# A change to a kernel

A Trainium2 kernel in raw Bass. Each change is traced through the code before it is run; then its result is given, and at the end why.

## The inputs

The reference program's inputs, by name, type and shape:

~~~text
x: float32 [6250, 64]
src: int32 [206250]
dst: int32 [206250]
edge_attr_16: float32 [206250, 16]
edge_attr_32: float32 [206250, 32]
edge_attr_64: float32 [206250, 64]
edge_type_8: int32 [206250]
L0_gnn_q1_w: float32 [64, 64]
L0_gnn_q1_b: float32 [64]
L0_gnn_k1_w: float32 [64, 64]
L0_gnn_k1_b: float32 [64]
L0_gnn_v1_w: float32 [64, 64]
L0_gnn_v1_b: float32 [64]
L0_gnn_e1_w: float32 [32, 64]
L0_gnn_s1_w: float32 [64, 64]
L0_gnn_s1_b: float32 [64]
L0_gnn_q2_w: float32 [64, 64]
L0_gnn_q2_b: float32 [64]
L0_gnn_k2_w: float32 [64, 64]
L0_gnn_k2_b: float32 [64]
L0_gnn_v2_w: float32 [64, 64]
L0_gnn_v2_b: float32 [64]
L0_gnn_e2_w: float32 [32, 64]
L0_gnn_s2_w: float32 [64, 64]
L0_gnn_s2_b: float32 [64]
L0_gnn_skip_w: float32 [128, 64]
L0_gnn_skip_b: float32 [64]
L1_gnn_basis: float32 [3, 4, 64, 64]
L1_gnn_comp: float32 [3, 8, 4]
L1_gnn_root: float32 [3, 64, 64]
L1_gnn_bias: float32 [3, 64]
L2_gnn_W1: float32 [64, 128]
L2_gnn_b1: float32 [128]
L2_gnn_ln_g: float32 [128]
L2_gnn_ln_b: float32 [128]
L2_gnn_W2: float32 [128, 64]
L2_gnn_b2: float32 [64]
L2_gnn_eps: float32 [1]
L3_gnn_W_l: float32 [64, 64]
L3_gnn_b_l: float32 [64]
L3_gnn_W_r: float32 [64, 64]
L3_gnn_W_e: float32 [16, 64]
L3_gnn_b_e: float32 [64]
~~~

## The kernel

This version passes the check below. Parts that the changes do not touch are left out, as marked.

~~~python
from contextlib import ExitStack, contextmanager
import concourse.bass as bass
from concourse import mybir
F32 = mybir.dt.float32
BF16 = mybir.dt.bfloat16
I32 = mybir.dt.int32
ALU = mybir.AluOpType
ACT = mybir.ActivationFunctionType
AX = mybir.AxisListType
P = 128
D = 64
N = 6250
# ... lines 13 to 18 stand in the diff
NT = 50
NROWS = NT * P
CHUNKS = 16
CW = 404
NCOLS = CHUNKS * CW
RELS = 8
BASES = 4
LAYERS = 3
COPIES = 4
# ... lines 28 to 30 left out
assert NROWS >= N + 1 + P and NCOLS >= N + P
WIDTHS = [
# ... lines 33 to 39 left out
    ("ident", 128), ("iota", 128), ("below", 128), ("lane", 1), ("trash", 1),
# ... lines 41 to 46 left out
    _at += _w
WTOTAL = _at
class Buffers:
    def __init__(self, nc, ctx):
        def sb(name, shape, dt):
            return ctx.enter_context(nc.sbuf_tensor(name, shape, dt))
# ... lines 53 to 59 stand in the diff
        self.src_ids = sb("src_ids", [P, T + SLOTS], I32)
        self.rel_ids = sb("rel_ids", [P, T + SLOTS], I32)
        self.dst_off = sb("dst_off", [P, T], F32)
        self.rel_wt = sb("rel_wt", [P, T], F32)
# ... lines 64 to 69 stand in the diff
        self.hot = sb("hot", [P, 4, P], F32)
        self.bcast_w = sb("bcast_w", [2, P], BF16)
        self.psum = ctx.enter_context(nc.psum_tensor("psum", [P, 8, 512], F32))
    def w(self, name, rows=P):
        a, n = WCOL[name]
        return self.weights[0:rows, a:a + n]
    def ident(self, n=P):
        a = WCOL["ident"][0]
        return self.weights[0:n, a:a + n]
@contextmanager
def stage(nc):
    before = nc.snapshot_sems()
    with ExitStack() as ctx:
# ... lines 83 to 88 stand in the diff
    return columns.rearrange("p (i u) -> p u i", u=SLOTS)
def load_inputs(nc, b, io):
    with stage(nc) as ctx:
        loaded, chain, folded, kept = sems(nc, ctx, "in_loaded", "in_chain", "in_folded", "in_kept")
        basis = b.acc[0:D, 0:LAYERS * BASES * D].rearrange("c (l b h) -> c l b h", l=LAYERS, b=BASES)
        comp = b.acc[0:D, LAYERS * BASES * D:LAYERS * BASES * D + LAYERS * RELS * BASES]
        block = ctx.enter_context(nc.Block())
        @block.sync
        def _(sp):
            sp.dma_start(b.weights[:, :], io["weights"]).then_inc(loaded, 16)
            sp.dma_start(b.acc[0:D, 0:LAYERS * BASES * D], io["basis"]).then_inc(loaded, 16)
# ... lines 100 to 104 left out
            sp.dma_start(b.window[:, :], io["window"]).then_inc(loaded, 16)
# ... lines 106 to 113 left out
        def _(dve):
            done = [0]
            def link(ins):
                done[0] += 1
                ins.then_inc(chain, 1)
                dve.wait_ge(chain, done[0])
            dve.wait_ge(loaded, 128)
            for l in range(LAYERS):
                for r in range(RELS):
                    out = b.rel_w[:, (l * RELS + r) * D:(l * RELS + r + 1) * D]
                    for k in range(BASES):
                        at = (l * RELS + r) * BASES + k
                        if k == 0:
                            link(dve.tensor_scalar(out, basis[:, l, k, :], comp[:, at:at + 1], None, ALU.mult))
# ... lines 128 to 133 stand in the diff
            dve.memset(b.bcast_w[0:2, :], 1.0).then_inc(kept, 1)
            dve.wait_ge(kept, 2)
            dve.memset(b.bcast_w[0:1, :], float(P)).then_inc(kept, 1)
            dve.wait_ge(folded, 2)
            for n in (1, 2):
                a = WCOL[f"qq{n}"][0] + D
                dve.tensor_copy(b.weights[0:65, a:a + 32], b.psum[0:65, n, 0:32]).then_inc(kept, 1)
            dve.wait_ge(kept, 5)
def turn_view(buffer, n):
    return buffer[0:TURNS, n * ROW:(n + 1) * ROW]
def carry_rows(pe, b, cols, n, carry_ready, carry_turned, k):
    pe.wait_ge(carry_ready, 2 * k + 1)
    for j in range(2):
        ins = pe.transpose(b.psum[0:n, 4 + j, 0:TURNS], cols[0:TURNS, j, 0:n], b.ident(TURNS))
    ins.then_inc(carry_turned, 1)
    pe.wait_ge(carry_ready, 2 * k + 2)
    pe.transpose(b.psum[0:TURNS, 7, 0:n], b.hot[0:n, 2, 0:TURNS], b.ident(n)).then_inc(carry_turned, 1)
# ... lines 151 to 166 left out
def lanes_from_turns(pe, b, source, ready, count, turned):
    pe.wait_ge(ready, count)
    for u in range(SLOTS):
        ins = pe.transpose(b.psum[:, u // 4, (u % 4) * P:(u % 4) * P + TURNS],
# ... lines 171 to 176 left out
def edge_tables(nc, b, io, rows_dram):
    with stage(nc) as ctx:
        loaded, chain, ready, turned, carry_ready, carry_turned, stored = sems(
# ... lines 180 to 188 left out
        this = b.node_b[0:TURNS, ROW:2 * ROW]
        ahead = b.node_b[0:TURNS, 2 * ROW:3 * ROW]
        behind = b.query[0:TURNS, 2 * ROW + 4:3 * ROW + 4]
        total = b.edge_t[0:TURNS, :]
# ... lines 193 to 219 left out
            def link(ins):
                done[0] += 1
                ins.then_inc(chain, 1)
                dve.wait_ge(chain, done[0])
# ... lines 224 to 280 left out
def node_rows(nc, b, source, weights, ncols, rows, table):
    with stage(nc) as ctx:
        staged, made, copied, gate = sems(nc, ctx, "nr_staged", "nr_made", "nr_copied", "nr_gate")
# ... lines 284 to 317 left out
        def _(sp):
            for u in range(NODE_SLOTS):
                sp.sem_inc(stored[u], 16)
            with sp.Fori(0, turns) as i:
                for u in range(NODE_SLOTS):
                    n = i * NODE_SLOTS + u
                    sp.wait_ge(copied, NODE_SLOTS + n + 1)
# ... lines 325 to 328 left out
def node_query(nc, b, source, weights):
    with stage(nc) as ctx:
        made, copied, gate = sems(nc, ctx, "nq_made", "nq_copied", "nq_gate")
        block = ctx.enter_context(nc.Block())
        @block.tensor
        def _(pe):
            with pe.Fori(0, CHUNKS // 2) as i:
                for u in range(2):
                    pe.wait_ge(copied, 2 * i + u + 1)
                    pe.sem_inc(gate, 1)
                    pe.matmul(b.psum[0:96, u, 0:CW], lhsT=weights,
                              rhs=source[0:D + 1, bass.ds((2 * i + u) * CW, CW)],
                              start=True, stop=True).then_inc(made, 1)
        @block.scalar
        def _(act):
            act.sem_inc(copied, 2)
            with act.Fori(0, CHUNKS // 2) as i:
                for u in range(2):
                    act.wait_ge(made, 2 * i + u + 1)
                    act.sem_inc(gate, 1)
                    act.copy(b.query[0:96, bass.ds((2 * i + u) * CW, CW)],
# ... lines 350 to 424 stand in the diff
        @block.scalar
# ... lines 426 to 435 stand in the diff
            for h in range(2):
# ... lines 437 to 457 stand in the diff
            nc, ctx, "sm_loaded", "sm_chain", "sm_turned", "sm_ready", "sm_carry_ready", "sm_carry_turned",
            "sm_shifted", "sm_raised")
        dst = b.query[0:TURNS, 0:ROW + 2].bitcast(I32)
        by_turn = b.query[0:TURNS, ROW + 2:2 * ROW + 2]
        ahead = b.query[0:TURNS, 2 * ROW + 2:3 * ROW + 2]
        onward, back, behind = (turn_view(b.acc, k) for k in range(3))
        cols = b.ring[0:TURNS, 0, 0:4].rearrange("p (w j n) -> p w j n", w=2, j=2)
        carried = b.ring[0:TURNS, 1, 0:2]
# ... lines 466 to 470 left out
        def _(pe):
            for u in range(SLOTS):
                ins = pe.transpose(b.psum[0:TURNS, u // 4, (u % 4) * P:(u % 4 + 1) * P],
                                   by_slot(b.score)[:, u, :], b.ident())
            ins.then_inc(turned, 1)
# ... lines 476 to 483 left out
        def _(dve):
            done = [0]
            def link(ins):
                done[0] += 1
                ins.then_inc(chain, 1)
                dve.wait_ge(chain, done[0])
# ... lines 490 to 494 left out
            dve.wait_ge(turned, 1)
# ... lines 496 to 511 left out
            dve.tensor_tensor(by_turn, by_turn, ahead, ALU.subtract).then_inc(shifted, 1)
            dve.wait_ge(turned, 2)
            copy_lanes(dve, link, b, b.score)
ATTEND, RELATE, AVERAGE = range(3)
SUM_ROWS = {ATTEND: 97, RELATE: 64, AVERAGE: 82}
def sum_edges(nc, b, io, what, source):
    rows = SUM_ROWS[what]
# ... lines 519 to 544 stand in the diff
                with sp.Fori(0, TURNS) as i:
# ... lines 546 to 552 stand in the diff
                                         io["ea32"][:, bass.ds(i * SLOTS + h * HALF, HALF), :]).then_inc(
                                             rows_in[h], 16)
                        else:
                            sp.wait_ge(extra, 2 * (2 * i + h) + 2)
                            sp.dma_start(feats16[:, half, :],
                                         io["ea16"][:, bass.ds(i * SLOTS + h * HALF, HALF), :]).then_inc(
# ... lines 559 to 605 stand in the diff
                dve.memset(b.ring[:, :, one:one + 1], 1.0).then_inc(cleared, 1)
# ... lines 607 to 635 stand in the diff
    rows = top.shape[0]
    with stage(nc) as ctx:
        made, read, gate, step = sems(nc, ctx, "ds_made", "ds_read", "ds_gate", "ds_step")
        t = b.edge_t[0:D, 0:2 * CW].rearrange("p (u n) -> p u n", u=2)
        block = ctx.enter_context(nc.Block())
        @block.tensor
        def _(pe):
            with pe.Fori(0, CHUNKS // 2) as i:
                for u in range(2):
                    at = bass.ds((2 * i + u) * CW, CW)
                    pe.wait_ge(read, 2 * i + u + 1)
                    pe.sem_inc(gate, 1)
# ... lines 648 to 650 left out
                    for k, (w, array, r) in enumerate(beside):
                        ins = pe.matmul(b.psum[0:D, 4 * u + 2, 0:CW], lhsT=w, rhs=array[0:r, at],
                                        start=(k == 0), stop=(k == len(beside) - 1))
                    ins.then_inc(made, 1)
# ... lines 655 to 673 left out
def add_root(nc, b, root, features):
    with stage(nc) as ctx:
        made, read, gate, step = sems(nc, ctx, "ar_made", "ar_read", "ar_gate", "ar_step")
# ... lines 677 to 698 left out
def add_rows(nc, b, parts, relu):
    with stage(nc) as ctx:
        staged, made, added, gate = sems(nc, ctx, "ad_staged", "ad_made", "ad_added", "ad_gate")
# ... lines 702 to 749 left out
def turn_nodes(nc, b, rows, width, turned_to, ones):
    with stage(nc) as ctx:
        staged, made, copied, gate = sems(nc, ctx, "tn_staged", "tn_made", "tn_copied", "tn_gate")
# ... lines 753 to 783 left out
def norm_x(nc, b, out):
    with stage(nc) as ctx:
        chain, asked, rooted, stored = sems(nc, ctx, "nx_chain", "nx_asked", "nx_rooted", "nx_stored")
# ... lines 787 to 793 left out
        def _(dve):
            done = [0]
            def link(ins):
                done[0] += 1
                ins.then_inc(chain, 1)
                dve.wait_ge(chain, done[0])
# ... lines 800 to 809 left out
        def _(sp):
            sp.wait_ge(asked, 2)
            sp.dma_start(out[0:full * P, :].rearrange("(t p) d -> p t d", p=P), x[:, 0:full, :]).then_inc(stored, 16)
            rest = out.shape[0] - full * P
            if rest:
                sp.dma_start(out[full * P:, :], x[0:rest, full, :]).then_inc(stored, 16)
# ... lines 816 to 824 stand in the diff
        feats = sems(nc, ctx, "me_feats0", "me_feats1")
        windows = sems(nc, ctx, "me_windows0", "me_windows1")
        sent = sems(nc, ctx, *[f"me_sent{k}" for k in range(COPIES)])
        big = b.query
        o = [0]
        def take(n):
            o[0] += n
            return big[:, o[0] - n:o[0]]
# ... lines 833 to 859 stand in the diff
                    starts = [sp.value_load(b.window[0:1, bass.ds(i * SLOTS + h * HALF + v, 1)],
# ... lines 861 to 956 stand in the diff
                    dve.wait_ge(ordered, 4 * k + 2)
                    dve.tensor_tensor(trash[:, half], trash[:, half], pick[:, half], ALU.mult).then_inc(ordered, 1)
                    dve.wait_ge(ordered, 4 * k + 3)
                    dve.wait_ge(freed, HALF + i * SLOTS + h * HALF)
                    dve.tensor_tensor(ids[:, half], trash[:, half], src_f[:, half], ALU.add).then_inc(ordered, 1)
                dve.wait_ge(ordered, 8 * i + 8)
        @block.gpsimd
        def _(pool):
            pool.wait_ge(zeroed, 1)
            for c in range(COPIES):
                pool.dma_start(partial[c].rearrange("(p t) d -> p (t d)", p=P),
                               b.acc[:, 0:NT * D]).then_inc(cleared, 16)
# ... lines 969 to 987 stand in the diff
            for c in range(COPIES):
                pool.wait_ge(sent[c], 16 * (SLOTS // COPIES) * TURNS)
def gather_partials(nc, b, partial):
    with stage(nc) as ctx:
        loaded, chain = sems(nc, ctx, "gp_loaded", "gp_chain")
        total = b.acc[:, 0:NT * D]
        parts = [b.query[:, 0:NT * D], b.query[:, NT * D:2 * NT * D],
# ... lines 995 to 997 left out
        def _(sp):
            with sp.Fori(0, NT) as t:
                for k in range(COPIES):
                    sp.dma_start(parts[k][:, bass.ds(t * D, D)],
                                 partial[k][bass.ds(t * P, P), :]).then_inc(loaded, 16)
            sp.wait_ge(loaded, 16 * COPIES * NT)
        @block.vector
        def _(dve):
            done = [0]
            def link(ins):
                done[0] += 1
                ins.then_inc(chain, 1)
                dve.wait_ge(chain, done[0])
            dve.wait_ge(loaded, 16 * COPIES * NT)
# ... lines 1012 to 1017 left out
def widen(nc, b):
    with stage(nc) as ctx:
        staged, made, copied, gate = sems(nc, ctx, "wi_staged", "wi_made", "wi_copied", "wi_gate")
# ... lines 1021 to 1052 left out
        chain, asked, rooted = sems(nc, ctx, "nw_chain", "nw_asked", "nw_rooted")
# ... lines 1054 to 1063 left out
            def link(ins):
                done[0] += 1
                ins.then_inc(chain, 1)
                dve.wait_ge(chain, done[0])
# ... lines 1068 to 1085 left out
    rows_dram = dram("rows_dram", (2, T * 2 * P), BF16)
    partial = [dram(f"partial{k}", (NROWS, D)) for k in range(COPIES)]
# ... lines 1088 to 1091 left out
        for n, source, target in ((1, b.node_a, b.node_b), (2, b.node_b, b.node_a)):
# ... lines 1093 to 1138 left out
    def lane(values, fill, extra=0):
# ... lines 1140 to 1228 left out
~~~

## The check

Each version is built for the chip and then run in the instruction-level simulator with its race detector on. The run must end, and the outputs must be finite and agree with the reference within bounds. A version can fail by a data race, a semaphore race, a deadlock, NaN or inf, wrong values, a read of memory that it has not written, or a refusal by the build. The simulator fills memory that was never written with NaN and refuses most reads of bytes that still belong to an earlier tile. The race detector takes semaphore waits and drains, with what follows from them, as order. Queue order serves between TensorE's matmuls and transposes, except in the row-tile case below; on another engine it does not order a compute instruction's write after an earlier compute instruction's read, whatever the distance. It also counts as data races, when nothing orders them, two engines on one PSUM bank and 32-partition quadrant, reads included; two matmuls from different row tiles of one tiling mode into one bank and quadrant; and two Pool instructions in which different Q7 cores both read or both write the same 16 partitions, the cores being counted from each operand's start partition. A wait on an engine's compute instruction covers its earlier compute instructions. Most reads of SBUF or PSUM bytes last written under another tensor's name are refused, padding included.

## Change 1, to the kernel above

~~~diff
--- before.py
+++ after.py
@@ -13,6 +13,8 @@
 E = 206250
 SLOTS = 16
 HALF = SLOTS // 2
+GROUP = 4
+GROUPS = SLOTS // GROUP
 TURNS = -(-E // (P * SLOTS))
 T = TURNS * SLOTS
 ROW = SLOTS * P
@@ -53,7 +55,7 @@
         self.node_a = sb("node_a", [P, NCOLS], F32)
         self.node_b = sb("node_b", [P, NCOLS], F32)
         self.query = sb("query", [P, NCOLS], F32)
-        self.acc = sb("acc", [P, NCOLS], F32)
+        self.acc = sb("acc", [P, N + GROUP * P + 2], F32)
         self.x = sb("x", [P, NT * D], F32)
         self.weights = sb("weights", [P, WTOTAL], F32)
         self.rel_w = sb("rel_w", [D, LAYERS * RELS * D], F32)
@@ -64,6 +66,8 @@
         self.is_last = sb("is_last", [P, T], F32)
         self.score = sb("score", [P, T], F32)
         self.window = sb("window", [1, T], I32)
+        self.window_gap = sb("window_gap", [1, T], I32)
+        self.ring_hot = sb("ring_hot", [P, 18 * SLOTS], F32)
         self.ring = sb("ring", [P, SLOTS, P], F32)
         self.ids = sb("ids", [P, SLOTS], I32)
         self.edge_t = sb("edge_t", [P, ROW], F32)
@@ -83,6 +87,8 @@
         yield ctx
     nc.clear_and_free_semaphores(nc.allocated_since(before))
     nc.all_engine_barrier()
+def tiles_of(g):
+    return range(g * GROUP, (g + 1) * GROUP)
 def sems(nc, ctx, *names):
     return [nc.alloc_semaphore(name=f"{n}_{nc.next_id()}") for n in names]
 def by_slot(columns):
@@ -128,6 +134,9 @@
                         else:
                             link(dve.scalar_tensor_tensor(out=out, in0=basis[:, l, k, :], scalar=comp[:, at:at + 1],
                                                           in1=out, op0=ALU.mult, op1=ALU.add))
+            starts, gaps = (a[:, :].rearrange("o (n u) -> o n u", u=GROUP) for a in (b.window, b.window_gap))
+            link(dve.tensor_tensor(gaps, starts, starts[:, :, 0:1].broadcast_to([1, T // GROUP, GROUP]),
+                                   ALU.subtract))
             link(dve.scalar_tensor_tensor(out=b.rel_ids[:, :], in0=b.src_ids[:, :], scalar=float(RELS),
                                           in1=b.rel_ids[:, :], op0=ALU.mult, op1=ALU.add))
             dve.memset(b.node_b[64:65, :], 1.0).then_inc(kept, 1)
@@ -350,75 +359,77 @@
                              b.psum[0:96, u, 0:CW]).then_inc(copied, 1)
 def edge_scores(nc, b, io, table, values):
     with stage(nc) as ctx:
-        ids, turned, keyed, scored, picked, gate, offs, cleared = sems(
-            nc, ctx, "sc_ids", "sc_turned", "sc_keyed", "sc_scored", "sc_picked", "sc_gate", "sc_offs",
-            "sc_cleared")
-        got = sems(nc, ctx, *[f"sc_got{u}" for u in range(SLOTS)])
+        ids, turned, keyed, scored, picked, gate, offs, kept = sems(
+            nc, ctx, "sc_ids", "sc_turned", "sc_keyed", "sc_scored", "sc_picked", "sc_gate", "sc_offs", "sc_kept")
+        got = sems(nc, ctx, *[f"sc_got{g}" for g in range(GROUPS)])
         spilled = sems(nc, ctx, "sc_spilled0", "sc_spilled1")
         feats = sems(nc, ctx, "sc_feats0", "sc_feats1")
-        off16 = b.hot[:, 0, 0:2 * SLOTS].rearrange("p (a u) -> p a u", a=2)
-        junk = b.hot[:, 1:3, :]
-        score16 = b.hot[:, 3, 0:SLOTS]
+        off16 = b.hot[:, 0, 0:SLOTS]
+        score16 = b.hot[:, 0, SLOTS:2 * SLOTS]
         block = ctx.enter_context(nc.Block())
         @block.gpsimd
         def _(pool):
             with pool.Fori(0, TURNS) as i:
-                for u in range(SLOTS):
-                    h = u // HALF
-                    if u % HALF == 0:
+                for g in range(GROUPS):
+                    h = g // 2
+                    if g % 2 == 0:
                         pool.wait_ge(ids, 2 * i + h + 1)
                         pool.wait_ge(spilled[h], 16 * i + 16)
-                    pool.wait_ge(turned, i * SLOTS + u + 1)
+                    pool.wait_ge(turned, i * GROUPS + g + 1)
                     pool.sem_inc(gate, 1)
-                    pool.indirect_dma_start(
-                        out=b.ring[:, u, :], out_offset=None, in_=table,
-                        in_offset=bass.IndirectOffsetOnAxis(ap=b.ids[:, u:u + 1], axis=0)).then_inc(got[u], 16)
+                    for u in tiles_of(g):
+                        pool.indirect_dma_start(
+                            out=b.ring[:, u, :], out_offset=None, in_=table,
+                            in_offset=bass.IndirectOffsetOnAxis(ap=b.ids[:, u:u + 1], axis=0)).then_inc(got[g], 16)
         @block.sync
         def _(sp):
             for h in range(2):
                 sp.sem_inc(spilled[h], 16)
             with sp.Fori(0, TURNS) as i:
                 for h in range(2):
-                    sp.wait_ge(scored, i * SLOTS + (h + 1) * HALF)
+                    sp.wait_ge(scored, i * GROUPS + 2 * h + 2)
                     sp.dma_start(b.edge_t[D:D + 32, h * HALF * P:(h + 1) * HALF * P],
                                  io["ea32_t"][:, bass.ds(i * ROW + h * HALF * P, HALF * P)]).then_inc(feats[h], 16)
                 for h in range(2):
-                    for u in range(h * HALF, (h + 1) * HALF):
-                        sp.wait_ge(got[u], 16 * i + 16)
+                    for g in (2 * h, 2 * h + 1):
+                        sp.wait_ge(got[g], 16 * GROUP * (i + 1))
                     sp.dma_start(values[:, bass.ds(i * SLOTS + h * HALF, HALF), :],
                                  b.ring[:, h * HALF:(h + 1) * HALF, D:2 * D]).then_inc(spilled[h], 16)
             for h in range(2):
                 sp.wait_ge(spilled[h], 16 * TURNS + 16)
-        def turn_key(pe, i, u):
-            pe.wait_ge(got[u], 16 * i + 16)
-            pe.wait_ge(keyed, i * SLOTS + u + 1)
+        def turn_keys(pe, i, g):
+            pe.wait_ge(got[g], 16 * GROUP * (i + 1))
+            pe.wait_ge(keyed, i * GROUPS + g + 1)
             pe.sem_inc(gate, 1)
-            pe.transpose(b.psum[0:D, u % 2, 0:P], b.ring[:, u, 0:D], b.ident()).then_inc(turned, 1)
-        def score(pe, i, u, start):
-            pe.wait_ge(keyed, 2 + i * SLOTS + u + 1)
-            if u % HALF == 0:
-                pe.wait_ge(feats[u // HALF], 16 * i + 16)
-            pe.wait_ge(picked, i * SLOTS + u + 1)
+            for u in tiles_of(g):
+                ins = pe.transpose(b.psum[0:D, g % 2, (u % GROUP) * P:(u % GROUP + 1) * P], b.ring[:, u, 0:D],
+                                   b.ident())
+            ins.then_inc(turned, 1)
+        def score(pe, i, g, starts):
+            pe.wait_ge(keyed, 2 + i * GROUPS + g + 1)
+            if g % 2 == 0:
+                pe.wait_ge(feats[g // 2], 16 * i + 16)
+            pe.wait_ge(picked, i * GROUPS + g + 1)
             pe.sem_inc(gate, 1)
-            pe.matmul(b.psum[:, 2 + u % 2, 0:P], lhsT=b.edge_t[0:96, u * P:(u + 1) * P],
-                      rhs=b.query[0:96, bass.ds(start, P)], start=True, stop=True).then_inc(scored, 1)
+            for u in tiles_of(g):
+                ins = pe.matmul(b.psum[:, 2 + g % 2, (u % GROUP) * P:(u % GROUP + 1) * P],
+                                lhsT=b.edge_t[0:96, u * P:(u + 1) * P],
+                                rhs=b.query[0:96, bass.ds(starts[u % GROUP], P)], start=True, stop=True)
+            ins.then_inc(scored, 1)
         def pe_turn(pe, i, last):
-            for h in range(2):
-                starts = [pe.value_load(b.window[0:1, bass.ds(i * SLOTS + h * HALF + v, 1)],
-                                        min_val=0, max_val=N) for v in range(HALF)]
-                for v in range(HALF):
-                    u = h * HALF + v
-                    score(pe, i, u, starts[v])
-                    if u + 2 < SLOTS:
-                        turn_key(pe, i, u + 2)
-                    elif not last:
-                        turn_key(pe, i + 1, u + 2 - SLOTS)
+            for g in range(GROUPS):
+                starts = [pe.value_load(b.window[0:1, bass.ds(i * SLOTS + u, 1)], min_val=0, max_val=N)
+                          for u in tiles_of(g)]
+                if g + 1 < GROUPS:
+                    turn_keys(pe, i, g + 1)
+                elif not last:
+                    turn_keys(pe, i + 1, 0)
+                score(pe, i, g, starts)
         @block.tensor
         def _(pe):
-            pe.sem_inc(turned, SLOTS)
-            pe.sem_inc(scored, SLOTS)
-            turn_key(pe, 0, 0)
-            turn_key(pe, 0, 1)
+            pe.sem_inc(turned, GROUPS)
+            pe.sem_inc(scored, GROUPS)
+            turn_keys(pe, 0, 0)
             with pe.Fori(0, TURNS - 1) as i:
                 pe_turn(pe, i, False)
             pe_turn(pe, TURNS - 1, True)
@@ -426,10 +437,10 @@
         def _(act):
             act.sem_inc(keyed, 2)
             with act.Fori(0, TURNS) as i:
-                for u in range(SLOTS):
-                    act.wait_ge(turned, SLOTS + i * SLOTS + u + 1)
-                    act.wait_ge(scored, i * SLOTS + u + 1)
-                    act.copy(b.edge_t[0:D, u * P:(u + 1) * P], b.psum[0:D, u % 2, 0:P]).then_inc(keyed, 1)
+                for g in range(GROUPS):
+                    act.wait_ge(turned, GROUPS + i * GROUPS + g + 1)
+                    act.wait_ge(scored, i * GROUPS + g + 1)
+                    act.copy(b.edge_t[0:D, g * GROUP * P:(g + 1) * GROUP * P], b.psum[0:D, g % 2, :]).then_inc(keyed, 1)
         @block.vector
         def _(dve):
             dve.sem_inc(picked, 2)
@@ -437,21 +448,23 @@
                 dve.tensor_copy(b.ids[:, h * HALF:(h + 1) * HALF],
                                 b.src_ids[:, h * HALF:(h + 1) * HALF]).then_inc(ids, 1)
             with dve.Fori(0, TURNS) as i:
-                dve.tensor_copy(off16[:, 0, :], b.dst_off[:, bass.ds(i * SLOTS, SLOTS)]).then_inc(offs, 1)
+                dve.tensor_copy(off16, b.dst_off[:, bass.ds(i * SLOTS, SLOTS)]).then_inc(offs, 1)
                 dve.wait_ge(offs, i + 1)
-                for u in range(SLOTS):
-                    dve.wait_ge(scored, SLOTS + i * SLOTS + u + 1)
-                    dve.scalar_tensor_tensor(
-                        out=junk[:, u % 2, :], in0=b.w("iota"), scalar=off16[:, 0, u:u + 1],
-                        in1=b.psum[:, 2 + u % 2, 0:P], op0=ALU.is_equal, op1=ALU.mult,
-                        accum_out=score16[:, u:u + 1]).then_inc(picked, 1)
-                    if u % HALF == HALF - 1:
-                        h = u // HALF
+                for g in range(GROUPS):
+                    dve.wait_ge(scored, GROUPS + i * GROUPS + g + 1)
+                    for u in tiles_of(g):
+                        found = b.psum[:, 2 + g % 2, (u % GROUP) * P:(u % GROUP + 1) * P]
+                        ins = dve.scalar_tensor_tensor(
+                            out=found, in0=b.w("iota"), scalar=off16[:, u:u + 1], in1=found,
+                            op0=ALU.is_equal, op1=ALU.mult, accum_out=score16[:, u:u + 1])
+                    ins.then_inc(picked, 1)
+                    if g % 2 == 1:
+                        h = g // 2
                         dve.tensor_copy(b.ids[:, h * HALF:(h + 1) * HALF],
                                         b.src_ids[:, bass.ds((i + 1) * SLOTS + h * HALF, HALF)]).then_inc(ids, 1)
-                dve.wait_ge(picked, 2 + (i + 1) * SLOTS)
-                dve.tensor_copy(b.score[:, bass.ds(i * SLOTS, SLOTS)], score16).then_inc(cleared, 1)
-                dve.wait_ge(cleared, i + 1)
+                dve.wait_ge(picked, 2 + (i + 1) * GROUPS)
+                dve.tensor_copy(b.score[:, bass.ds(i * SLOTS, SLOTS)], score16).then_inc(kept, 1)
+                dve.wait_ge(kept, i + 1)
 def softmax_parts(nc, b, io):
     with stage(nc) as ctx:
         loaded, chain, turned, ready, carry_ready, carry_turned, shifted, raised = sems(
@@ -519,26 +532,30 @@
     weight = {ATTEND: b.score, RELATE: b.rel_wt, AVERAGE: None}[what]
     index = {ATTEND: None, RELATE: b.rel_ids, AVERAGE: b.src_ids}[what]
     with stage(nc) as ctx:
-        ids, hot, summed, added, gate, offs, cleared, extra = sems(
-            nc, ctx, "su_ids", "su_hot", "su_summed", "su_added", "su_gate", "su_offs", "su_cleared", "su_extra")
-        got = sems(nc, ctx, *[f"su_got{u}" for u in range(SLOTS)]) if index is not None else None
+        ids, hot, summed, added, gate, offs, cleared, extra, zeroed = sems(
+            nc, ctx, "su_ids", "su_hot", "su_summed", "su_added", "su_gate", "su_offs", "su_cleared", "su_extra",
+            "su_zeroed")
+        got = sems(nc, ctx, *[f"su_got{g}" for g in range(GROUPS)]) if index is not None else None
         rows_in = sems(nc, ctx, "su_rows0", "su_rows1")
-        off16 = b.edge_t[:, 0:2 * SLOTS].rearrange("p (a u) -> p a u", a=2)
-        wt16 = b.edge_t[:, 2 * SLOTS:4 * SLOTS].rearrange("p (a u) -> p a u", a=2)
-        feats16 = b.edge_t[:, 4 * SLOTS:20 * SLOTS].rearrange("p (u f) -> p u f", u=SLOTS)
+        off16, wt16 = b.ring_hot[:, 0:SLOTS], b.ring_hot[:, SLOTS:2 * SLOTS]
+        feats16 = b.ring_hot[:, 2 * SLOTS:18 * SLOTS].rearrange("p (u f) -> p u f", u=SLOTS)
+        hots = b.edge_t[:, 0:2 * GROUP * P].rearrange("p (g u n) -> p g u n", g=2, u=GROUP)
+        zeros = b.edge_t[0:1, 2 * GROUP * P:2 * GROUP * P + 320].bitcast(BF16)
         block = ctx.enter_context(nc.Block())
         if index is not None:
             @block.gpsimd
             def _(pool):
                 with pool.Fori(0, TURNS) as i:
-                    for u in range(SLOTS):
-                        if u % HALF == 0:
-                            pool.wait_ge(ids, 2 * i + u // HALF + 1)
-                        pool.wait_ge(summed, i * SLOTS + u + 1)
+                    for g in range(GROUPS):
+                        if g % 2 == 0:
+                            pool.wait_ge(ids, 2 * i + g // 2 + 1)
+                        pool.wait_ge(summed, i * GROUPS + g + 1)
                         pool.sem_inc(gate, 1)
-                        pool.indirect_dma_start(
-                            out=b.ring[:, u, 0:D], out_offset=None, in_=source,
-                            in_offset=bass.IndirectOffsetOnAxis(ap=b.ids[:, u:u + 1], axis=0)).then_inc(got[u], 16)
+                        for u in tiles_of(g):
+                            pool.indirect_dma_start(
+                                out=b.ring[:, u, 0:D], out_offset=None, in_=source,
+                                in_offset=bass.IndirectOffsetOnAxis(ap=b.ids[:, u:u + 1], axis=0)
+                            ).then_inc(got[g], 16)
         if what != RELATE:
             @block.sync
             def _(sp):
@@ -546,7 +563,7 @@
                     for h in range(2):
                         half = slice(h * HALF, (h + 1) * HALF)
                         if what == ATTEND:
-                            sp.wait_ge(summed, i * SLOTS + (h + 1) * HALF)
+                            sp.wait_ge(summed, i * GROUPS + 2 * h + 2)
                             sp.dma_start(b.ring[:, half, 0:D],
                                          source[:, bass.ds(i * SLOTS + h * HALF, HALF), :]).then_inc(rows_in[h], 16)
                             sp.dma_start(b.ring[:, half, D:D + 32],
@@ -559,47 +576,64 @@
                                              rows_in[h], 16)
         @block.tensor
         def _(pe):
-            pe.sem_inc(summed, SLOTS)
+            pe.sem_inc(summed, GROUPS)
+            pe.wait_ge(zeroed, 1)
             with pe.Fori(0, TURNS) as i:
-                for u in range(SLOTS):
+                for g in range(GROUPS):
+                    away = [None] + [pe.value_load(b.window_gap[0:1, bass.ds(i * SLOTS + u, 1)],
+                                                   min_val=0, max_val=(GROUP - 1) * P)
+                                     for u in tiles_of(g)[1:]]
+                    pe.wait_ge(added, i * GROUPS + g + 1)
+                    bank = b.psum[0:rows, g % 2, :]
+                    pe.matmul(bank, lhsT=zeros[:, 0:rows], rhs=zeros[:, P:P + 512], start=True, stop=False,
+                              skip_group_check=True)
                     if index is not None:
-                        pe.wait_ge(got[u], 16 * i + 16)
-                    if what == ATTEND and u % HALF == 0:
-                        pe.wait_ge(rows_in[u // HALF], 32 * i + 32)
-                    if what == AVERAGE and u % HALF == 0:
-                        pe.wait_ge(extra, 4 + 2 * (2 * i + u // HALF) + 2)
-                    pe.wait_ge(hot, i * SLOTS + u + 1)
-                    pe.wait_ge(added, i * SLOTS + u + 1)
-                    pe.matmul(b.psum[0:rows, u % 4, 0:P], lhsT=b.ring[:, u, 0:rows], rhs=b.hot[:, u % 4, :],
-                              start=True, stop=True).then_inc(summed, 1)
-        def make_hot(dve, i, u, a):
-            dve.wait_ge(summed, SLOTS - 4 + i * SLOTS + u + 1)
-            if weight is None:
-                ins = dve.tensor_scalar(b.hot[:, u % 4, :], b.w("iota"), off16[:, a, u:u + 1], None, ALU.is_equal)
-            else:
-                ins = dve.tensor_scalar(b.hot[:, u % 4, :], b.w("iota"), off16[:, a, u:u + 1],
-                                        wt16[:, a, u:u + 1], ALU.is_equal, ALU.mult)
+                        pe.wait_ge(got[g], 16 * GROUP * (i + 1))
+                    if what == ATTEND and g % 2 == 0:
+                        pe.wait_ge(rows_in[g // 2], 32 * i + 32)
+                    if what == AVERAGE and g % 2 == 0:
+                        pe.wait_ge(extra, 4 + 2 * (2 * i + g // 2) + 2)
+                    pe.wait_ge(hot, i * GROUPS + g + 1)
+                    pe.sem_inc(gate, 1)
+                    for v, u in enumerate(tiles_of(g)):
+                        place = bank[:, 0:P] if v == 0 else b.psum[0:rows, g % 2, bass.ds(away[v], P)]
+                        ins = pe.matmul(place, lhsT=b.ring[:, u, 0:rows], rhs=hots[:, g % 2, v, :],
+                                        start=False, stop=(v == GROUP - 1), skip_group_check=True)
+                    ins.then_inc(summed, 1)
+        def make_hots(dve, i, g):
+            dve.wait_ge(summed, GROUPS - 2 + i * GROUPS + g + 1)
+            for v, u in enumerate(tiles_of(g)):
+                if weight is None:
+                    ins = dve.tensor_scalar(hots[:, g % 2, v, :], b.w("iota"), off16[:, u:u + 1], None, ALU.is_equal)
+                else:
+                    ins = dve.tensor_scalar(hots[:, g % 2, v, :], b.w("iota"), off16[:, u:u + 1],
+                                            wt16[:, u:u + 1], ALU.is_equal, ALU.mult)
             ins.then_inc(hot, 1)
-        def fetch(dve, i, count):
-            dve.tensor_copy(off16[:, 0, :], b.dst_off[:, bass.ds(i * SLOTS, SLOTS)]).then_inc(offs, 1)
+        def fetch(dve, i):
+            dve.tensor_copy(off16, b.dst_off[:, bass.ds(i * SLOTS, SLOTS)]).then_inc(offs, 1)
             if weight is not None:
-                dve.tensor_copy(wt16[:, 0, :], weight[:, bass.ds(i * SLOTS, SLOTS)]).then_inc(offs, 1)
+                dve.tensor_copy(wt16, weight[:, bass.ds(i * SLOTS, SLOTS)]).then_inc(offs, 1)
             else:
                 dve.sem_inc(offs, 1)
             dve.wait_ge(offs, 2 * i + 2)
         def mark_last(dve, i, h):
             half = slice(h * HALF, (h + 1) * HALF)
             dve.wait_ge(rows_in[h], 16 * i + 16)
-            dve.wait_ge(summed, i * SLOTS + (h + 1) * HALF)
+            dve.wait_ge(summed, i * GROUPS + 2 * h + 2)
             flag = b.is_last[:, bass.ds(i * SLOTS + h * HALF, HALF)].rearrange("p (u o) -> p u o", o=1)
             dve.tensor_tensor(b.ring[:, half, 65:81], feats16[:, half, :],
                               flag.broadcast_to([P, HALF, 16]), ALU.mult).then_inc(extra, 1)
             dve.tensor_copy(b.ring[:, half, 81:82], flag).then_inc(extra, 1)
         @block.vector
         def _(dve):
-            dve.sem_inc(added, 4)
+            dve.memset(zeros, 0.0).then_inc(zeroed, 1)
+            dve.sem_inc(added, 2)
             if what == AVERAGE:
                 dve.sem_inc(extra, 4)
+            if index is not None:
+                for h in range(2):
+                    dve.tensor_copy(b.ids[:, h * HALF:(h + 1) * HALF],
+                                    index[:, h * HALF:(h + 1) * HALF]).then_inc(ids, 1)
             dve.memset(b.acc[0:rows, :], 0.0).then_inc(cleared, 1)
             if what != RELATE:
                 one = D if what == AVERAGE else 96
@@ -607,29 +641,22 @@
                 dve.wait_ge(cleared, 2)
             else:
                 dve.wait_ge(cleared, 1)
-            if index is not None:
-                for h in range(2):
-                    dve.tensor_copy(b.ids[:, h * HALF:(h + 1) * HALF],
-                                    index[:, h * HALF:(h + 1) * HALF]).then_inc(ids, 1)
             with dve.Fori(0, TURNS) as i:
-                fetch(dve, i, 0)
-                for h in range(2):
-                    if what == AVERAGE:
-                        mark_last(dve, i, h)
-                    starts = [dve.value_load(b.window[0:1, bass.ds(i * SLOTS + h * HALF + v, 1)],
-                                             min_val=0, max_val=N) for v in range(HALF)]
-                    if h == 0:
-                        make_hot(dve, i, 0, 0)
-                        make_hot(dve, i, 1, 0)
-                    for v in range(HALF):
-                        u = h * HALF + v
-                        if u + 2 < SLOTS:
-                            make_hot(dve, i, u + 2, 0)
-                        dve.wait_ge(summed, SLOTS + i * SLOTS + u + 1)
-                        dve.wait_ge(added, 4 + i * SLOTS + u)
-                        place = b.acc[0:rows, bass.ds(starts[v], P)]
-                        dve.tensor_tensor(place, place, b.psum[0:rows, u % 4, 0:P], ALU.add).then_inc(added, 1)
-                    if index is not None:
+                fetch(dve, i)
+                for g in range(GROUPS):
+                    if what == AVERAGE and g % 2 == 0:
+                        mark_last(dve, i, g // 2)
+                    start = dve.value_load(b.window[0:1, bass.ds(i * SLOTS + g * GROUP, 1)], min_val=0, max_val=N)
+                    if g == 0:
+                        make_hots(dve, i, 0)
+                    if g + 1 < GROUPS:
+                        make_hots(dve, i, g + 1)
+                    dve.wait_ge(summed, GROUPS + i * GROUPS + g + 1)
+                    dve.wait_ge(added, 2 + i * GROUPS + g)
+                    place = b.acc[0:rows, bass.ds(start, GROUP * P)]
+                    dve.tensor_tensor(place, place, b.psum[0:rows, g % 2, :], ALU.add).then_inc(added, 1)
+                    if index is not None and g % 2 == 1:
+                        h = g // 2
                         dve.tensor_copy(b.ids[:, h * HALF:(h + 1) * HALF],
                                         index[:, bass.ds((i + 1) * SLOTS + h * HALF, HALF)]).then_inc(ids, 1)
 def divide_sums(nc, b, top, under, least, beside, relu, source, target):
@@ -816,9 +843,8 @@
             sp.wait_ge(stored, 32 if rest else 16)
 def scatter_messages(nc, b, io, table, rows_dram, partial):
     with stage(nc) as ctx:
-        broadcast, spread, equal, moved, joined, ordered, offs, chain = sems(
-            nc, ctx, "me_broadcast", "me_spread", "me_equal", "me_moved", "me_joined", "me_ordered",
-            "me_offs", "me_chain")
+        broadcast, spread, hot, moved, joined, ordered, offs = sems(
+            nc, ctx, "me_broadcast", "me_spread", "me_hot", "me_moved", "me_joined", "me_ordered", "me_offs")
         message, relued, copied, zeroed, cleared, freed = sems(
             nc, ctx, "me_message", "me_relued", "me_copied", "me_zeroed", "me_cleared", "me_freed")
         key_rows = sems(nc, ctx, "me_key_rows0", "me_key_rows1")
@@ -833,27 +859,27 @@
         win = take(SLOTS * D).rearrange("p (u d) -> p u d", u=SLOTS)
         feat = take(SLOTS * D).rearrange("p (u d) -> p u d", u=SLOTS)
         keys = take(ROW)[0:2, :].bitcast(BF16).rearrange("p (u w) -> p u w", u=SLOTS)
-        out_hot = take(2 * P).rearrange("p (u n) -> p u n", u=2)
-        same = take(4 * P).rearrange("p (u n) -> p u n", u=4)
-        msg = take(4 * D).rearrange("p (u d) -> p u d", u=4)
-        total = take(HALF * D).rearrange("p (u d) -> p u d", u=HALF)
-        junk = take(P)
+        out_hot = b.hot
+        same, before = (b.edge_t[:, k * 2 * GROUP * P:(k + 1) * 2 * GROUP * P].rearrange(
+            "p (g u n) -> p g u n", g=2, u=GROUP) for k in range(2))
+        msg = take(2 * GROUP * D).rearrange("p (g u d) -> p g u d", g=2, u=GROUP)
+        total = take(2 * GROUP * D).rearrange("p (g u d) -> p g u d", g=2, u=GROUP)
         src_f = take(SLOTS)
         earlier = take(SLOTS)
         pick = take(SLOTS)
         trash = take(SLOTS)
         ids = b.ids
-        key_dram = rows_dram
+        bc = b.psum[:, 0:4, :].rearrange("p (g q) (v w e) -> p g q v w e", g=2, v=2, w=2)
         block = ctx.enter_context(nc.Block())
         @block.sync
         def _(sp):
             with sp.Fori(0, TURNS) as i:
                 for h in range(2):
                     half = slice(h * HALF, (h + 1) * HALF)
-                    sp.wait_ge(message, i * SLOTS + (h + 1) * HALF)
+                    sp.wait_ge(message, i * GROUPS + 2 * h + 2)
                     for r in range(2):
                         sp.dma_start(keys[r:r + 1, half, :].rearrange("o u w -> o (u w)"),
-                                     key_dram[r:r + 1, bass.ds((i * SLOTS + h * HALF) * 2 * P, HALF * 2 * P)]
+                                     rows_dram[r:r + 1, bass.ds((i * SLOTS + h * HALF) * 2 * P, HALF * 2 * P)]
                                      ).then_inc(key_rows[h], 16)
                     sp.dma_start(feat[:, half, :],
                                  io["ea64"][:, bass.ds(i * SLOTS + h * HALF, HALF), :]).then_inc(feats[h], 16)
@@ -861,96 +887,112 @@
                                             min_val=0, max_val=N) for v in range(HALF)]
                     for v in range(HALF):
                         sp.dma_start(win[:, h * HALF + v, :], table[bass.ds(starts[v], P), :]).then_inc(windows[h], 16)
-        def bcast(pe, i, u):
-            if u % HALF == 0:
-                pe.wait_ge(key_rows[u // HALF], 32 * i + 32)
-            pe.wait_ge(spread, i * SLOTS + u + 1)
-            pe.matmul(b.psum[:, u % 2, 0:2 * P], lhsT=b.bcast_w[0:2, :], rhs=keys[0:2, u, :],
-                      start=True, stop=True).then_inc(broadcast, 1)
-        def pick_rows(pe, i, u):
-            if u % HALF == 0:
-                pe.wait_ge(windows[u // HALF], (16 * HALF) * (i + 1))
-            pe.wait_ge(spread, 2 + i * SLOTS + u + 1)
-            pe.wait_ge(message, SLOTS - 2 + i * SLOTS + u + 1)
-            pe.matmul(b.psum[:, 2 + u % 2, 0:D], lhsT=out_hot[:, u % 2, :], rhs=win[:, u, :],
-                      start=True, stop=True).then_inc(moved, 1)
-        def join(pe, i, u):
-            pe.wait_ge(relued, i * SLOTS + u + 1)
-            pe.wait_ge(copied, i * SLOTS + u + 1)
-            pe.matmul(b.psum[:, 4 + u % 2, 0:D], lhsT=same[:, u % 4, :], rhs=msg[:, u % 4, :],
-                      start=True, stop=True).then_inc(joined, 1)
+        def bcast(pe, i, g):
+            if g % 2 == 0:
+                pe.wait_ge(key_rows[g // 2], 32 * i + 32)
+            pe.wait_ge(spread, i * GROUPS + g + 1)
+            for q in range(2):
+                u = g * GROUP + 2 * q
+                ins = pe.matmul(b.psum[:, 2 * (g % 2) + q, :], lhsT=b.bcast_w[0:2, :],
+                                rhs=keys[0:2, u:u + 2, :].rearrange("p u w -> p (u w)"), start=True, stop=True)
+            ins.then_inc(broadcast, 1)
+        def pick_rows(pe, i, g):
+            if g % 2 == 0:
+                pe.wait_ge(windows[g // 2], (16 * HALF) * (i + 1))
+            pe.wait_ge(hot, i * GROUPS + g + 1)
+            pe.wait_ge(message, GROUPS - 2 + i * GROUPS + g + 1)
+            for v, u in enumerate(tiles_of(g)):
+                ins = pe.matmul(b.psum[:, 4 + g % 2, v * D:(v + 1) * D], lhsT=out_hot[:, v, :], rhs=win[:, u, :],
+                                start=True, stop=True)
+            ins.then_inc(moved, 1)
+        def join(pe, i, g):
+            pe.wait_ge(relued, i * GROUPS + g + 1)
+            pe.wait_ge(copied, i * GROUPS + g + 1)
+            for v in range(GROUP):
+                ins = pe.matmul(b.psum[:, 6 + g % 2, v * D:(v + 1) * D], lhsT=same[:, g % 2, v, :],
+                                rhs=msg[:, g % 2, v, :], start=True, stop=True)
+            ins.then_inc(joined, 1)
         def pe_turn(pe, i, last, first=False):
-            for u in range(SLOTS):
-                if u + 1 < SLOTS:
-                    bcast(pe, i, u + 1)
+            for g in range(GROUPS):
+                if g + 1 < GROUPS:
+                    bcast(pe, i, g + 1)
                 elif not last:
                     bcast(pe, i + 1, 0)
-                pick_rows(pe, i, u)
-                if u >= 2:
-                    join(pe, i, u - 2)
+                pick_rows(pe, i, g)
+                if g >= 1:
+                    join(pe, i, g - 1)
                 elif not first:
-                    join(pe, i - 1, u - 2 + SLOTS)
+                    join(pe, i - 1, GROUPS - 1)
         @block.tensor
         def _(pe):
-            pe.sem_inc(joined, 4)
+            pe.sem_inc(joined, 2)
             bcast(pe, 0, 0)
             pe_turn(pe, 0, False, True)
             with pe.Fori(1, TURNS - 1) as i:
                 pe_turn(pe, i, False)
             pe_turn(pe, TURNS - 1, True)
-            join(pe, TURNS - 1, SLOTS - 2)
-            join(pe, TURNS - 1, SLOTS - 1)
+            join(pe, TURNS - 1, GROUPS - 1)
         @block.scalar
         def _(act):
             act.sem_inc(copied, 2)
-            def relu(i, u):
-                act.wait_ge(message, SLOTS + i * SLOTS + u + 1)
-                act.activation(msg[:, u % 4, :], msg[:, u % 4, :], ACT.Relu).then_inc(relued, 1)
-            def copy(i, u):
-                act.wait_ge(joined, 4 + i * SLOTS + u + 1)
-                act.wait_ge(freed, HALF + i * SLOTS + u + 1)
-                act.copy(total[:, u % HALF, :], b.psum[:, 4 + u % 2, 0:D]).then_inc(copied, 1)
+            def relu(i, g):
+                act.wait_ge(message, GROUPS + i * GROUPS + g + 1)
+                act.activation(msg[:, g % 2, :, :], msg[:, g % 2, :, :], ACT.Relu).then_inc(relued, 1)
+            def copy(i, g):
+                act.wait_ge(joined, 2 + i * GROUPS + g + 1)
+                act.wait_ge(freed, HALF + i * SLOTS + g * GROUP + GROUP)
+                act.copy(total[:, g % 2, :, :], b.psum[:, 6 + g % 2, 0:GROUP * D].rearrange(
+                    "p (u d) -> p u d", u=GROUP)).then_inc(copied, 1)
             def act_turn(i, first):
-                for u in range(SLOTS):
-                    relu(i, u)
-                    if u >= 2:
-                        copy(i, u - 2)
+                for g in range(GROUPS):
+                    relu(i, g)
+                    if g >= 1:
+                        copy(i, g - 1)
                     elif not first:
-                        copy(i - 1, u - 2 + SLOTS)
+                        copy(i - 1, GROUPS - 1)
             act_turn(0, True)
             with act.Fori(1, TURNS) as i:
                 act_turn(i, False)
-            copy(TURNS - 1, SLOTS - 2)
-            copy(TURNS - 1, SLOTS - 1)
+            copy(TURNS - 1, GROUPS - 1)
         @block.vector
         def _(dve):
             dve.memset(b.acc[:, 0:NT * D], 0.0).then_inc(zeroed, 1)
             dve.sem_inc(spread, 2)
-            dve.sem_inc(message, SLOTS)
+            dve.sem_inc(message, GROUPS)
+            def add_feats(i, g):
+                dve.wait_ge(moved, i * GROUPS + g + 1)
+                if g % 2 == 0:
+                    dve.wait_ge(feats[g // 2], 16 * i + 16)
+                dve.tensor_tensor(msg[:, g % 2, :, :].rearrange("p u d -> p (u d)"),
+                                  b.psum[:, 4 + g % 2, 0:GROUP * D],
+                                  feat[:, g * GROUP:(g + 1) * GROUP, :].rearrange("p u d -> p (u d)"),
+                                  ALU.add).then_inc(message, 1)
             with dve.Fori(0, TURNS) as i:
                 dve.tensor_copy(src_f, b.src_ids[:, bass.ds(i * SLOTS, SLOTS)]).then_inc(offs, 1)
                 dve.wait_ge(offs, i + 1)
-                for h in range(2):
-                    for v in range(HALF):
-                        u = h * HALF + v
-                        n = i * SLOTS + u
-                        dve.wait_ge(broadcast, n + 1)
-                        dve.wait_ge(joined, n + 1)
-                        dve.tensor_scalar(same[:, u % 4, :], b.psum[:, u % 2, 0:P], src_f[:, u:u + 1], None,
-                                          ALU.is_equal).then_inc(equal, 1)
-                        dve.tensor_scalar(out_hot[:, u % 2, :], b.psum[:, u % 2, P:2 * P], b.w("lane"), None,
-                                          ALU.is_equal).then_inc(spread, 1)
-                        dve.wait_ge(equal, n + 1)
-                        dve.tensor_tensor_reduce(junk, same[:, u % 4, :], b.w("below"), 1.0, 0.0, ALU.mult,
-                                                 ALU.add, earlier[:, u:u + 1]).then_inc(chain, 1)
-                        dve.wait_ge(moved, n + 1)
-                        if u % HALF == 0:
-                            dve.wait_ge(feats[h], 16 * i + 16)
-                        dve.tensor_tensor(msg[:, u % 4, :], b.psum[:, 2 + u % 2, 0:D], feat[:, u, :],
-                                          ALU.add).then_inc(message, 1)
+                for g in range(GROUPS):
+                    n = i * GROUPS + g
+                    dve.wait_ge(broadcast, n + 1)
+                    for q in range(2):
+                        ins = dve.tensor_scalar(out_hot[:, 2 * q:2 * q + 2, :], bc[:, g % 2, q, :, 1, :],
+                                                b.w("lane"), None, ALU.is_equal)
+                    ins.then_inc(hot, 1)
+                    dve.wait_ge(joined, n + 1)
+                    for v, u in enumerate(tiles_of(g)):
+                        dve.tensor_scalar(same[:, g % 2, v, :], bc[:, g % 2, v // 2, v % 2, 0, :],
+                                          src_f[:, u:u + 1], None, ALU.is_equal)
+                    for v, u in enumerate(tiles_of(g)):
+                        ins = dve.scalar_tensor_tensor(
+                            out=before[:, g % 2, v, :], in0=bc[:, g % 2, v // 2, v % 2, 0, :], scalar=src_f[:, u:u + 1],
+                            in1=b.w("below"), op0=ALU.is_equal, op1=ALU.mult, accum_out=earlier[:, u:u + 1])
+                    ins.then_inc(spread, 1)
+                    add_feats(i, g)
+                    if g % 2 == 0:
+                        continue
+                    h = g // 2
                     half = slice(h * HALF, (h + 1) * HALF)
                     k = 2 * i + h
-                    dve.wait_ge(chain, i * SLOTS + (h + 1) * HALF)
+                    dve.wait_ge(spread, 2 + n + 1)
                     dve.tensor_scalar(pick[:, half], earlier[:, half], 0.0, None, ALU.is_gt).then_inc(ordered, 1)
                     dve.tensor_scalar(trash[:, half], src_f[:, half], -1.0, b.w("trash"),
                                       ALU.mult, ALU.add).then_inc(ordered, 1)
@@ -969,19 +1011,19 @@
             pool.wait_ge(cleared, 16 * COPIES)
             pool.sem_inc(freed, COPIES + HALF)
             def pool_turn(i, first):
-                for u in range(SLOTS):
-                    h = u // HALF
-                    pool.wait_ge(copied, 2 + i * SLOTS + u + 1)
-                    if u % HALF == 0:
-                        pool.wait_ge(ordered, 4 * (2 * i + h) + 4)
-                    if not first or u >= COPIES:
-                        pool.wait_ge(sent[u % COPIES], 16 * (i * (SLOTS // COPIES) + u // COPIES))
-                    pool.sem_inc(freed, 1)
-                    pool.indirect_dma_start(
-                        out=partial[u % COPIES],
-                        out_offset=bass.IndirectOffsetOnAxis(ap=ids[:, u:u + 1], axis=0),
-                        in_=total[:, u % HALF, :], in_offset=None,
-                        compute_op=ALU.add).then_inc(sent[u % COPIES], 16)
+                for g in range(GROUPS):
+                    pool.wait_ge(copied, 2 + i * GROUPS + g + 1)
+                    if g % 2 == 0:
+                        pool.wait_ge(ordered, 4 * (2 * i + g // 2) + 4)
+                    for v, u in enumerate(tiles_of(g)):
+                        if not first or u >= COPIES:
+                            pool.wait_ge(sent[u % COPIES], 16 * (i * (SLOTS // COPIES) + u // COPIES))
+                        pool.sem_inc(freed, 1)
+                        pool.indirect_dma_start(
+                            out=partial[u % COPIES],
+                            out_offset=bass.IndirectOffsetOnAxis(ap=ids[:, u:u + 1], axis=0),
+                            in_=total[:, g % 2, v, :], in_offset=None,
+                            compute_op=ALU.add).then_inc(sent[u % COPIES], 16)
             pool_turn(0, True)
             with pool.Fori(1, TURNS) as i:
                 pool_turn(i, False)
~~~

### Trace

1. Hunks in order.
 - Constants `GROUP = 4`, `GROUPS = 4`. `acc` goes from 6464 to 6764 columns.
 - New `window_gap` [1, T] I32 and `ring_hot` [P, 288]; helper `tiles_of`.
 - `load_inputs`: one DVE subtract fills `window_gap`.
 - `edge_scores`: groups of four tiles; banks 0-1 keys, 2-3 scores; sems `got[g]`, `turned`, `keyed`, `scored`, `picked` count groups; the pick writes PSUM in place.
 - `sum_edges`: banks 0-1; a zeroing bf16 matmul, then four accumulating fp32 matmuls, three of them at register offsets; hots and zeros in `edge_t`, small tables in `ring_hot`.
 - `scatter_messages`: banks 0-3 broadcast, 4-5 moved, 6-7 joined; `out_hot` in `hot`, `same`/`before` in `edge_t`; sems per group.

2. Space. TURNS = 101, T = 1616. Growth is 1200 + 6464 + 1152 = 8816 bytes per partition. The printed buffers without `weights` sum to 195312 bytes, against about 212992 usable by the Trainium skill's SBUF page. That leaves 17680 bytes, or 4420 columns, for `weights`; WTOTAL is left out, so the total cannot be formed. Bounds inside buffers: a start of 6250 plus 512 is 6762, under 6764. `ring_hot` holds 16 + 16 + 256 = 288. `edge_t` holds hots 0..1023 and zeros 1024..1343. The query carve is 1024 + 1024 + 2048 + 512 + 512 + 64 = 5184, under 6464.

3. Is `window` loaded before the subtract? `sp.dma_start(b.window[:, :], ...)` increments `loaded`, and DVE does `wait_ge(loaded, 128)`. `gaps` and `starts` are [1, 404, 4]; `link` waits for completion, and the stage barrier comes before any PE `value_load`. The 384 bound on gaps needs nearby windows within a group. The host lines are left out. With 206250 edges on 6250 nodes a tile spans about four nodes; the last group with real edges is 1608..1611, and 1612..1615 are all padding.

4. `edge_scores`, gathers. With n = 4i + g, pool waits `turned` n+1; the initial 4 make that key turn n-4. PE waits `got[g]` at 64(i+1), the full count of four DMAs. Can next-turn increments meet an old wait? Pool at turn i+1 needs `turned` past (i,g), which PE posted after its wait, and `spilled[h]` at 16(i+1)+16, which SP posts after waiting on both `got` of that half. Closed. The `ids` rewrite of half h follows `wait_ge(scored, GROUPS + n + 1)` for odd g, and PE had waited both `got` before those scores.

5. Key path. `turn_keys(n)` waits `keyed` n+1, initial 2: copy n-2 done, so bank g%2 is free. ACT copy n waits `scored` n+1: score n-4 done, so its `edge_t` slot is free. Score n waits `keyed` n+3 (copy n) and `picked` n+1 (pick n-2, same bank). SP's feature load waits `scored` 4i+2h+2, which is the whole half of turn i-1.

6. Does `turn_keys(i+1, 0)` before `score(i, 3)` deadlock? It needs gather (i+1,0): `ids` at 2i+3, posted by DVE after group 1 of turn i; `spilled[0]` of turn i, which needs feature waits only up to `scored` 4i+4 (turn i-1) and `got[0]`, `got[1]`; and `turned` 4i+5, which is key turn (i,0). None needs score (i,3). For i = 0 and i = 99 the same holds; `last` drops the call at turn 100.

7. The pick: `out=found, ..., in1=found` is fp32 in PSUM with `iota` in SBUF, so one PSUM input and a 4-byte write, legal by the Trainium skill's PSUM page. PE is then in the other score bank. Four start=True matmuls in one bank clear bits only, not data, and nothing accumulates there. `off16` is rewritten after `wait_ge(picked, 2 + (i+1)*GROUPS)`, and `score16` after `kept`. Both closed.

8. `sum_edges` accumulation. The zero matmul is K=1, `zeros[:, 0:rows]` by `zeros[:, P:P+512]`; 640 bf16 elements come from 320 words. DVE writes them and posts `zeroed`, which PE waits. It starts the whole bank over `rows` partitions, setting bits on all 512 columns; later matmuls use start=False with the same rows, so they add. A register offset of at most 384 plus 128 ends at 512, within the bank.

9. Are the K=1 and K=128 matmuls different row tiles of one mode? The first is in a 32-row tile at row 0, the others use the full 128 rows from row 0. They are different modes, so the stated conflict rule does not name them, and the Trainium skill says MATMULs start and complete in program order. Closed for the printed check. `skip_group_check=True` is a builder option; no printed line shows it failing.

10. Counts there. PE waits `added` n+1, initial 2: add n-2 done, bank free. DVE's add n waits `summed` n+5 and `added` n+2, so the previous read-modify-write of `acc`, which overlaps, is complete. `make_hots(n)` waits `summed` n+3: group n-2 done, slot n%2 free. At g = 0 both hots 0 and 1 are made: n+1 needs group n-1, already awaited. `fetch` overwrites `off16` and `wt16` after DVE waited for group (i-1,3), whose matmuls followed `hot`; the WAR is ordered transitively.

11. AVERAGE: SP waits `extra` 2(2i+h)+2, initial 4, so the same half's previous mark is done. `mark_last` waits `summed` 4i+2h+2, freeing ring columns 65:82. Mark h=1 comes at g=2, before DVE waits for that group, while PE waits for that mark's `extra` only at g=2: no cycle. ATTEND `rows_in` 32(i+1) counts two DMAs. The moved `ids` copies now precede the memset; they touch `ids` only. Ring's one-column is ordered by `cleared` before any `hot`.

12. `scatter_messages`, PSUM. Two tiles fill one bank: 2 x 256 bf16 columns give 512 outputs. `bc` splits (v w e) = 2x2x128; tile u = 4g+2q+v lands at bank 2(g%2)+q, half v, w=0 source, w=1 lane, as read. `bcast(n)` waits `spread` n+1: DVE's group n-2 is finished, the `out_hot` reads being earlier DVE instructions. `pick_rows` waits `message` n+3, group n-2. `join` waits `copied` n+1, copy n-2.

13. `out_hot` is single-buffered: does DVE overwrite it under the PE? Group n's `add_feats` does `wait_ge(moved, n + 1)` before group n+1 writes. Closed. `same` and `msg` slot n%2 follow `joined` n+1, join n-2. `before` is never read; its rewrite at n+2 follows `broadcast`, which followed `spread` of n. `earlier` is read after `wait_ge(spread, 2 + n + 1)` and rewritten after `ordered` 8i+8.

14. `total` and `freed`. Copy n waits 8 + 4n + 4; the initial 12 leave 4n pool increments, so tile 4n-1 has passed its `sent` waits and tiles through 4n-5 have landed, exactly group n-2. For `ids` half h the wait leaves 16i+8h-4 increments; tiles through 16i+8h-9 have landed, exactly the last of that half in turn i-1.

15. Cycle check at odd n: DVE waits for pool tile 4n-9, in group n-3. That needs copy n-3 and `ordered` from DVE group n-2, already posted; copy n-3 needs join n-3 and pool tile 4n-13, group n-4. Join n-2, needed by DVE group n, needs relu n-2 and copy n-4; PE reaches it after pick n-1. `bcast(n+1)` needs `spread` of n-1. Nothing returns to group n. The end: `join(GROUPS - 1)` and `copy` are issued once, matching 404 groups.

16. Weighing. No fault was found. The riskiest new access is the register-placed accumulating matmul `b.psum[0:rows, g % 2, bass.ds(away[v], P)]`; it closes on the preceding start=True zero matmul, and on `wait_ge(added, i * GROUPS + g + 1)` for the bank. What remains is unseen: WTOTAL, hidden full-width uses of `acc`, and builder acceptance. The forecast is a pass.

Verdict before the run: it passes the check (chance of passing: 77 in 100).

### Result

The version passed the check.

## Why change 1 passed

A near version failed with a data race:

~~~text
RaceCondition: Single-core race (core 0)
WRITE(hot) without proper synchronization with prior op WRITE(hot) which is DVE instruction #288, but this WRITE is only synchronized with DVE instructions through #287.
[cut]
~~~

From that version to this one:

~~~diff
--- before.py
+++ after.py
@@ -367,5 +367,4 @@
         off16 = b.hot[:, 0, 0:SLOTS]
         score16 = b.hot[:, 0, SLOTS:2 * SLOTS]
-        junk = b.hot[:, 1:3, :]
         block = ctx.enter_context(nc.Block())
         @block.gpsimd
@@ -455,7 +454,7 @@
                     dve.wait_ge(scored, GROUPS + i * GROUPS + g + 1)
                     for u in tiles_of(g):
+                        found = b.psum[:, 2 + g % 2, (u % GROUP) * P:(u % GROUP + 1) * P]
                         ins = dve.scalar_tensor_tensor(
-                            out=junk[:, u % 2, :], in0=b.w("iota"), scalar=off16[:, u:u + 1],
-                            in1=b.psum[:, 2 + g % 2, (u % GROUP) * P:(u % GROUP + 1) * P],
+                            out=found, in0=b.w("iota"), scalar=off16[:, u:u + 1], in1=found,
                             op0=ALU.is_equal, op1=ALU.mult, accum_out=score16[:, u:u + 1])
                     ins.then_inc(picked, 1)
@@ -861,7 +860,7 @@
         feat = take(SLOTS * D).rearrange("p (u d) -> p u d", u=SLOTS)
         keys = take(ROW)[0:2, :].bitcast(BF16).rearrange("p (u w) -> p u w", u=SLOTS)
-        out_hot = b.edge_t[:, 0:GROUP * P].rearrange("p (u n) -> p u n", u=GROUP)
-        same = b.edge_t[:, GROUP * P:3 * GROUP * P].rearrange("p (g u n) -> p g u n", g=2, u=GROUP)
-        junk = b.edge_t[:, 3 * GROUP * P:4 * GROUP * P].rearrange("p (u n) -> p u n", u=GROUP)
+        out_hot = b.hot
+        same, before = (b.edge_t[:, k * 2 * GROUP * P:(k + 1) * 2 * GROUP * P].rearrange(
+            "p (g u n) -> p g u n", g=2, u=GROUP) for k in range(2))
         msg = take(2 * GROUP * D).rearrange("p (g u d) -> p g u d", g=2, u=GROUP)
         total = take(2 * GROUP * D).rearrange("p (g u d) -> p g u d", g=2, u=GROUP)
@@ -985,5 +984,5 @@
                     for v, u in enumerate(tiles_of(g)):
                         ins = dve.scalar_tensor_tensor(
-                            out=junk[:, v, :], in0=bc[:, g % 2, v // 2, v % 2, 0, :], scalar=src_f[:, u:u + 1],
+                            out=before[:, g % 2, v, :], in0=bc[:, g % 2, v // 2, v % 2, 0, :], scalar=src_f[:, u:u + 1],
                             in1=b.w("below"), op0=ALU.is_equal, op1=ALU.mult, accum_out=earlier[:, u:u + 1])
                     ins.then_inc(spread, 1)
~~~

In `edge_scores`, four picks per group run on DVE with no wait between them, since only the last `ins` increments `picked`. The rule, from the check and the message, is that queue order on DVE does not order two writes of the same bytes.

The near version wrote `junk[:, u % 2, :]` in `hot`. Tile 2 of a group rewrote tile 0's bytes, and tile 3 rewrote tile 1's. The message reports such a write to `hot`, unsynchronized with DVE #288 and covered only through #287. The pair is likely tiles 0 and 2, with #287 the awaited `off16` copy.

The passing lines write to `found`, which gives each tile of a group its own 128 PSUM columns. The next write to that bank is a score matmul two groups later, after `pe.wait_ge(picked, i * GROUPS + g + 1)`. The pick that follows waits on `scored`, so the chain is complete. The accumulator columns `score16[:, u:u + 1]` are also distinct within a turn.

The scatter lines carried a like risk: `junk[:, v, :]` was reused by every group, while the broadcast wait proves only group n-2; only an even group is covered, by the `dve.wait_ge(spread, 2 + n + 1)` of the odd group before it. That race is not run. `before[:, g % 2, v, :]` reuses a slot after two groups, which `dve.wait_ge(broadcast, n + 1)` covers through `pe.wait_ge(spread, i * GROUPS + g + 1)`. Moving `out_hot` to `b.hot` frees the columns for it.

The trace in hindsight. The forecast was right. Step 13 closed the reuse of `before` with the true chain: `broadcast` follows `spread` of group n-2. Step 7 judged the in-place pick legal and closed the table reuse, but never asked whether the four unwaited DVE writes overlap each other, which is the risk that broke the near version. Step 2 left `weights` open and step 3 left the 384 bound to unprinted host lines; the pass settles that the build found room and that the test's gaps were acceptable. Step 9's doubt about `skip_group_check=True` is settled for this build and simulator. The chip's behaviour is not settled by the run.

To carry over. When per-tile increments are merged into one per group, check every scratch output that DVE discards: each needs distinct bytes until a wait that covers the earlier write or an explicit drain, as by a rotation no shorter than the distance the remaining waits prove.
